# A change to a kernel

A Trainium2 kernel in raw Bass. Each change is traced through the code before it is run; then its result is given, and at the end why.

## The inputs

From the reference program:

~~~python
kernel_name = 'mk_conv_attn_hybrid_d2_conv_nchw384_r2_3d1904'
~~~

The reference program's inputs, by name, type and shape:

~~~text
x: float32 [16, 192, 32, 32]
L0_conv_ln_g: float32 [192, 32, 32]
L0_conv_ln_b: float32 [192, 32, 32]
L0_conv_wq_p: float32 [8, 24, 24]
L0_conv_bq_p: float32 [8, 24]
L0_conv_wq_d: float32 [192, 1, 3, 3]
L0_conv_bq_d: float32 [192]
L0_conv_wk_p: float32 [8, 24, 24]
L0_conv_bk_p: float32 [8, 24]
L0_conv_wk_d: float32 [192, 1, 3, 3]
L0_conv_bk_d: float32 [192]
L0_conv_wv_p: float32 [8, 24, 24]
L0_conv_bv_p: float32 [8, 24]
L0_conv_wv_d: float32 [192, 1, 3, 3]
L0_conv_bv_d: float32 [192]
L0_conv_alpha: float32 [8]
L0_conv_w_f: float32 [192, 192]
L0_conv_b_f: float32 [192]
L1_attn_W_qkv: float32 [576, 192]
L1_attn_W_proj: float32 [192, 192]
L1_attn_b_proj: float32 [192]
L1_ffn_gate_w: float32 [192, 4]
L1_ffn_gate_b: float32 [4]
L1_ffn_w1: float32 [4, 192, 768]
L1_ffn_b1: float32 [4, 768]
L1_ffn_w2: float32 [4, 768, 192]
L1_ffn_b2: float32 [4, 192]
~~~

## The kernel

This version passes the check below. Parts that the changes do not touch are left out, as marked.

~~~python
from contextlib import ExitStack
import concourse.bass as bass
from concourse import mybir
F32 = mybir.dt.float32
F32R = mybir.dt.float32r
BF16 = mybir.dt.bfloat16
I32 = mybir.dt.int32
U32 = mybir.dt.uint32
ALU = mybir.AluOpType
ACT = mybir.ActivationFunctionType
AX = mybir.AxisListType.X
NEG = -3.0e38
P = 128
BANK = 512
def hybrid_block_kernel(nc, x, ln_g, ln_b, conv_w, conv_bias_row, conv_taps, conv_bias, alpha_rows, w_f_t, b_f,
                        w_qkv_a, w_qkv_b, w_proj, w_proj_t, b_proj, gate_w_a, gate_w_b, gate_b, w1_a, w1_b, b1_t,
                        w2, b2, out):
    B, C, SH, SW = x.shape
    N = SH * SW
    NC = N // P
    HALF = C // 2
    NH, HC = conv_w.shape[1], conv_w.shape[0]
    HPH = NH // 2
    CM = conv_w.shape[2]
    PW = SW + 2
    XP = 1160
    SL = SH * PW
    TAPS = [3 * dy + dx for dy in range(3) for dx in range(3)]
    SHIFT = [PW * dy + dx for dy in range(3) for dx in range(3)]
    STACKS = [TAPS[:5], TAPS[5:]]
    KROWS = [(HC + 1) * len(s) for s in STACKS]
# ... lines 32 to 37 left out
    CB = C - P
    CE = C + E
# ... lines 40 to 45 stand in the diff
    NT = NBLK * J
    W1L = HID
    WL = 4 * W1L + J * 2 * C
    BL = J + C
    scratch = nc.dram_tensor("padded_scratch", [C, XP], F32, kind="Internal").ap()
    inside_taps = nc.dram_tensor("inside_taps", [len(TAPS), SL], F32, kind="Internal").ap()
# ... lines 52 to 56 left out
    with ExitStack() as ctx:
        base = (nc.sbuf_base + 31) // 32 * 32
        place = [0]
        def at(name, shape, dt, offset):
            return nc.alloc_sbuf_tensor_at(name, shape, dt, offset=base + offset)
# ... lines 62 to 66 left out
        def sb(name, shape, dt=F32):
            t = at(name, shape, dt, place[0])
            place[0] += size(shape, dt)
            return t
        def sb_split(name, shape):
            hi = sb(name + "_hi", shape, F32R)
            src = at(name + "_src", shape, F32, place[0])
# ... lines 74 to 77 left out
        RING = 4 * 2 * SL
        ring = [[at(f"ring{p}_{s}", [P, 2, SL], F32, (2 * p + s) * RING) for s in range(2)] for p in range(PAIRS)]
        x_sb = at("x_sb", [HALF, 2, N], F32, 2 * (PAIRS - 1) * RING)
        lng = at("lng", [HALF, 2, N], F32, 2 * PAIRS * RING)
        lnb = at("lnb", [HALF, 2, N], F32, 2 * PAIRS * RING + 4 * 2 * N)
        assert 2 * PAIRS * RING + 2 * 4 * 2 * N <= place[0]
        ident = sb("ident", [P, P])
# ... lines 85 to 98 stand in the diff
        bf_bc = sb("bf_bc", [P, CE])
        gcol = sb("gate_cols", [HALF, E])
# ... lines 101 to 112 stand in the diff
        before = sb("before", [P, E, E])
        before_k = sb("before_k", [P, NC, NC])
        opens = sb("opens", [P, NBLK // 2])
        minus_half = sb("minus_half", [P, 8])
# ... lines 117 to 125 stand in the diff
        tmv2 = sb("tmv2", [P, NC, 2])
        rstd2 = sb("rstd2", [P, 2, NC])
        mx = sb("mx", [P, NC, H])
        mx_far = sb("mx_far", [P, NC, H])
        mneg = [sb(f"mneg{g}", [P, NC, len(hs), 2], F32R) for g, hs in enumerate(GROUPS)]
# ... lines 131 to 150 left out
        R_T = place[0]
        T0 = sb("T0_hi", [P, N], F32R)
        T1 = sb("T1", [P, N], F32R)
        T2 = sb("T2_lo", [P, N], F32R)
        mrow = [at(f"mrow{g}", [2 * len(GROUPS[g]), N], F32R, R_T + 4096 * g) for g in range(3)]
# ... lines 156 to 167 stand in the diff
            return t
        gs, gx, gate, chosen, rank = (rt(name, [NC, E]) for name in "gs gx gate chosen rank".split())
        gcmp, geq = rt("gcmp", [NC, E, E]), rt("geq", [NC, E, E])
# ... lines 171 to 185 stand in the diff
        wp_src = [at(f"wp_src{i}", [P, C], F32, R + 65 * K + 768 * i) for i in range(4)]
        bp_src = at("bp_src", [P, 2], F32, R + 69 * K)
# ... lines 188 to 193 stand in the diff
        zeros = at("zeros", [P, TPC * C], F32, R + 48 * K)
# ... lines 195 to 214 left out
        def bank(b, n=1):
            return ps[:, b * BANK:(b + n) * BANK]
        def sem(name):
            return ctx.enter_context(nc.semaphore(name))
        def sems(text):
            return map(sem, text.split())
        conv_ps, qkT_ps, logit_ps, attnT_ps, mix_ps, y_ps = sems("conv_ps qkT_ps logit_ps attnT_ps mix_ps y_ps")
        lnT_ps, qk_ps, v_ps, s_ps, mT_ps, st_ps, p_used, o_ps, stat_ps, count_ps = sems(
# ... lines 223 to 241 stand in the diff
        cur_sb, bcur_sb, xT_ps, xT_hi, xT_lo, up_ps, gelu_sb, lo_sb, down_ps, acc_ps, y_acc, yrow_sb = sems(
            "cur_sb bcur_sb xT_ps xT_hi xT_lo up_ps gelu_sb lo_sb down_ps acc_ps y_acc yrow_sb")
        outT_ps, outs_sb, comb = sems("outT_ps outs_sb comb")
        xgt_ld = [sem(f"xgt_ld{n}") for n in range(3)]
        yrow_st = [sem(f"yrow_st{n}") for n in range(2)]
        got_ld = [sem(f"got_ld{n}") for n in range(2)]
        tt_ld = [sem(f"tt_ld{n}") for n in range(2)]
        out_st = [sem(f"out_st{n}") for n in range(2)]
# ... lines 250 to 252 left out
        def unpad_image(pool, i):
# ... lines 254 to 256 left out
            for h in range(2):
                nc.gpsimd.tensor_copy(xn[:, h, :].rearrange("p (a b) -> p a b", b=SW), interior(h)).then_inc(xn_flat, 1)
        def last_opened(i):
# ... lines 260 to 266 stand in the diff
            sp.dma_start(scratch.rearrange("(h p) l -> p h l", h=2), xpad[:, :, :]).then_inc(scr_w, 16)
            sp.wait_ge(scr_w, 16 * (i + 1))
            for p in range(PAIRS):
                for s, taps in enumerate(STACKS):
                    for j, tap in enumerate(taps):
                        src = scratch[2 * p * HC:2 * (p + 1) * HC, SHIFT[tap]:SHIFT[tap] + SL]
                        sp.dma_start(ring[p][s][HC * j:HC * (j + 1), :, :],
                                     src.rearrange("(h c) l -> c h l", c=HC)).then_inc(ring_ld[p], 16)
# ... lines 275 to 332 left out
        QK_ORDER = [(0, 0), (1, 0), (0, 1), (2, 0), (1, 1), (2, 1)]
# ... lines 334 to 342 left out
        COUNT_BANK = 7
        COUNT_COL = 0
# ... lines 345 to 357 left out
        LATE_USES = []
# ... lines 359 to 365 left out
        def _(sp):
# ... lines 367 to 370 left out
            sp.dma_start(wp_src[1][0:CB, :], w_proj[P:C, :]).then_inc(w_ld["proj"], 16)
            sp.dma_start(wp_src[2][0:P, :], w_proj_t[0:P, :]).then_inc(w_ld["proj"], 16)
            sp.dma_start(wp_src[3][0:CB, :], w_proj_t[P:C, :]).then_inc(w_ld["proj"], 16)
            sp.dma_start(bp_src[:, 0:1], b_proj[0:P].rearrange("(p a) -> p a", a=1)).then_inc(w_ld["proj"], 16)
# ... lines 375 to 383 stand in the diff
            sp.dma_start(ident_g[P - HALF:HALF, HALF:HALF + E], gate_w_b[0:CB, :]).then_inc(w_ld["gate"], 16)
            sp.dma_start(gw_bc[:, 0:P, :], gate_w_a.partition_broadcast(P)).then_inc(w_ld["gate"], 16)
            sp.dma_start(gw_bc[:, P:C, :], gate_w_b[0:CB, :].partition_broadcast(P)).then_inc(w_ld["gate"], 16)
            sp.wait_ge(setup_pool, 2)
            sp.dma_start(mask_scratch.rearrange("(a l) -> a l", a=1), inside[:, :]).then_inc(w_ld["inside"], 16)
            sp.wait_ge(w_ld["inside"], 16)
            for tap in TAPS:
                sp.dma_start(inside_taps[tap:tap + 1, :],
                             mask_scratch[SHIFT[tap]:SHIFT[tap] + SL].rearrange("(a l) -> a l", a=1)
# ... lines 393 to 405 stand in the diff
            sp.dma_start(wqa_src[:, :], w_qkv_a).then_inc(w_ld["qkv"], 16)
            sp.dma_start(wqb_src[:, :], w_qkv_b).then_inc(w_ld["qkv"], 16)
            sp.wait_ge(dram_written, 16 * len(TAPS))
            for p in range(PAIRS):
                for s, taps in enumerate(STACKS):
                    nt = len(taps)
# ... lines 412 to 501 left out
                sp.wait_ge(yrow_st[n], 16 * ((NBLK + 1 - n) // 2))
# ... lines 503 to 508 stand in the diff
            g.memset(wtap[1][:, :, :], 0.0).then_inc(setup_pool, 1)
            g.memset(zeros[:, :], 0.0)
            g.memset(inside[:, :], 0.0).then_inc(inside_zero, 1)
            pool.wait_ge(inside_zero, 1)
            g.memset(inside[:, 0:PW * (SH + 2)].rearrange("p (a b) -> p a b", b=PW)[:, 1:SH + 1, 1:SW + 1], 1.0
                     ).then_inc(setup_pool, 1)
# ... lines 515 to 517 left out
            g.memset(ones128[:, :], 1.0)
# ... lines 519 to 525 stand in the diff
            g.memset(nblk[:, :, :], 0.0)
            g.memset(last_blk[:, :], 0.0)
            g.memset(total_b[:, :], 0.0)
            g.iota(opens[:, :], [[BANK, NBLK // 2]], base=0, channel_multiplier=0, allow_small_or_imprecise_dtypes=True)
            g.memset(keep_q[:, :], 0.0).then_inc(setup_pool, 1)
            pool.wait_ge(setup_pool, 3)
            for m in (ident, ident_bf):
                g.affine_select(out=m[:, :], in_=m[:, :], compare_op=ALU.not_equal, fill=1.0, base=0,
                                pattern=[[-1, P]], channel_multiplier=1)
            g.affine_select(out=keep_q[:, :], in_=keep_q[:, :], compare_op=ALU.is_ge, fill=NEG, base=0,
                            pattern=[[-1, P]], channel_multiplier=1)
            g.affine_select(out=earlier[:, :], in_=earlier[:, :], compare_op=ALU.is_ge, fill=0.0, base=-1,
                            pattern=[[1, P]], channel_multiplier=-1)
            g.affine_select(out=before[:, :, :], in_=before[:, :, :], compare_op=ALU.is_ge, fill=1.0, base=0,
# ... lines 540 to 551 stand in the diff
            g.memset(KS[96:98, :, :].bitcast(F32), 1.0)
            g.iota(order_r[TP, :], [[1, NBLK]], base=0, channel_multiplier=0, allow_small_or_imprecise_dtypes=True)
            g.memset(d_expert[TP, 1:E], 1.0)
            g.memset(d_expert[TP, 0:1], float(1 - E))
            g.memset(tab_f[TP, :], float(E - 1)).then_inc(setup_pool, 1)
            pool.wait_ge(setup_pool, 6)
            def token_rstd(i, j):
                pool.wait_ge(veps, 2 * i + j + 1)
                ch = slice(TPC * j, TPC * (j + 1))
                g.tensor_tensor(rstd[:, 1, ch], rstd[:, 0, ch], minus_half[:, 0:TPC], ALU.pow).then_inc(rstd_sb, 1)
            def token_rstd2(i, j):
                pool.wait_ge(veps2, 2 * i + j + 1)
                ch = slice(TPC * j, TPC * (j + 1))
                g.tensor_tensor(rstd2[:, 1, ch], rstd2[:, 0, ch], minus_half[:, 0:TPC], ALU.pow).then_inc(rstd2_sb, 1)
            def no_later_keys(i, d):
# ... lines 567 to 569 left out
                g.affine_select(out=first, in_=first, compare_op=ALU.is_ge, fill=0.0, base=0,
                                pattern=[[0, 2], [1, P]], channel_multiplier=-1).then_inc(causal_sb, 1)
# ... lines 572 to 635 left out
        def _(dve):
            v = nc.vector
            links = [0]
            def link(ins):
                links[0] += 1
                ins.then_inc(chain, 1)
                dve.wait_ge(chain, links[0])
# ... lines 643 to 660 left out
            def gain(i, h):
                if i == 0 and h == 0:
                    dve.wait_ge(w_ld["ln"], 32)
                v.scalar_tensor_tensor(out=x_sb[:, h, :], in0=x_sb[:, h, :], scalar=img[:, 0:1],
                                       in1=lng[:, h, :], op0=ALU.subtract, op1=ALU.mult).then_inc(xg_sb, 1)
            def shift(i, h):
# ... lines 667 to 672 left out
                rows = lambda a: a.rearrange("p (a b) -> p a b", b=SW)
                v.scalar_tensor_tensor(out=interior(h), in0=rows(x_sb[:, h, :]), scalar=img[:, 5:6],
                                       in1=rows(lnb[:, h, :]), op0=ALU.mult, op1=ALU.add).then_inc(xn_sb, 1)
            for q in range(4):
                stats(0, q)
# ... lines 678 to 683 stand in the diff
            for k, rows in enumerate((P, CB)):
                v.tensor_copy(bp_row[0:rows, k, :], bp_src[0:rows, k:k + 1].to_broadcast([rows, P])
                              ).then_inc(setup_dve, 1)
            variance(0, 4)
            for h in range(2):
# ... lines 689 to 695 stand in the diff
            v.tensor_copy(w2pb[:, 0:C], bank(1)[0:CB, 0:C])
# ... lines 697 to 703 stand in the diff
                link(v.tensor_copy(hi[:, :], src[:, :]))
                link(v.tensor_tensor(lo[:, :], src[:, :], hi[:, :].bitcast(F32), ALU.subtract))
            dve.wait_ge(w_ld["gate"], 96)
            dve.wait_ge(setup_pool, 6)
            def gate_columns(of, rows):
                link(v.tensor_tensor(gtmp[0:rows, :, :], of[:, 0:C].unsqueeze(1).to_broadcast([rows, E, C]),
# ... lines 710 to 735 stand in the diff
            def channel_attention(i, f):
# ... lines 737 to 744 stand in the diff
                if k % TPC:
                    v.bn_aggr(mv[:, k - 1, :], tstat[:, k - 1, :])
                link(ins)
                if k % TPC == TPC - 1:
                    link(v.bn_aggr(mv[:, k, :], tstat[:, k, :]))
                    ch = slice(k - TPC + 1, k + 1)
                    v.tensor_scalar(veps_of[:, 0, ch], mv[:, ch, 1], 1e-5, None, ALU.add).then_inc(signal, 1)
# ... lines 752 to 766 left out
            def low_qk(i, n):
                f, nh = QK_ORDER[n]
# ... lines 769 to 937 left out
            def route(i, step):
                if step == 0:
                    gating(i)
                    second_normed(i, 0)
                if step == 1:
                    second_normed(i, 1)
                if step == 2:
                    routing(i)
                    gate_weights(i)
                if step == 3:
                    row_ranks(i)
                    open_blocks(i)
                if step == 4:
                    block_rows(i)
                    slots(i)
# ... lines 953 to 968 stand in the diff
                        token_stats(i, k - 1, y_sb, k, tmv, rstd, veps)
                    if k == TPC + 2:
                        normed(i, 0)
                token_stats(i, NC - 1, y_sb, NC, tmv, rstd, veps)
# ... lines 973 to 993 left out
                def split(n):
                    hi, lo, src = splits[n]
# ... lines 996 to 1024 left out
                    second_stats(i, k)
                for k in range(TPC, NC):
# ... lines 1027 to 1033 stand in the diff
                dve.wait_ge(gelu_sb, n + 1)
                v.tensor_tensor(g_lo[:, n % 2, :], g32[:, n % 2, :], g_hi[:, n % 2, :].bitcast(F32),
# ... lines 1036 to 1044 left out
            def answer(r, pair):
# ... lines 1046 to 1053 left out
                for tt in (2 * pair, 2 * pair + 1):
                    dve.wait_ge(y_acc, TPC * r + tt + 1)
                    ins = v.tensor_tensor(y_sb2[r % 2][:, tt, :], bank(acc_bank(r, tt))[:, C:2 * C],
# ... lines 1057 to 1087 left out
            for pair in range(2):
                answer(NBLK - 1, pair)
            for u in range(len(UNITS)):
                if finish_block(u) >= NBLK:
                    for kk, a in TERMS:
                        combine(u, kk, a)
# ... lines 1094 to 1118 stand in the diff
            def high_channels(i, j):
                for b, dst in ((4 + 2 * j, T0), (5 + 2 * j, T1)):
                    act.wait_ge(lnT_ps, 4 * i + b - 3)
                    a.activation(dst[:, BANK * j:BANK * (j + 1)], bank(b), ACT.Copy).then_inc(T_hi, 1)
            def values_out(i, k):
                act.wait_ge(v_ps, NC * i + k + 1)
                a.activation(v_sb[:, k, :], bank(4 + k % 4)[:, 0:C], ACT.Copy).then_inc(v_done, 1)
            def maxima_row(i, g, half):
                act.wait_ge(mT_ps, ND2 * i + QC * g + half + 1)
                cols = slice(BANK * half, BANK * (half + 1))
                a.activation(mrow[g][:, cols], bank(schedule(i).bank["maxima", g, half])[0:2 * len(GROUPS[g]), :],
                             ACT.Copy).then_inc(mrow_sb, 1)
                act.wait_ge(mrow_sb, ND2 * i + QC * g + half + 1)
# ... lines 1132 to 1134 left out
            def half_out(i, g, c):
                act.wait_ge(p_used, NS * i + half_done(g, c))
                half = slice(64 * c, 64 * (c + 1))
# ... lines 1138 to 1151 stand in the diff
                    if n == QK_FIRST:
                        high_channels(i, 1)
                    f, nh = QK_ORDER[n]
                    act.wait_ge(qk_ps, NQ * i + n + 1)
                    a.activation(QKh[:, f, BANK * nh:BANK * (nh + 1)], bank(n % 4), ACT.Copy).then_inc(qk_hi, 1)
# ... lines 1157 to 1216 left out
        def _(pe):
            t = nc.tensor
            pe.wait_ge(setup_pool, 5)
# ... lines 1220 to 1222 left out
            pe.wait_ge(setup_dve, 3)
            wa, wb, wta, wtb = wp_src[0], wp_src[1][0:CB, :], wp_src[2], wp_src[3][0:CB, :]
            for b, rows, la, lb in ((0, P, wa[:, 0:P], wb[:, 0:P]), (1, CB, wa[:, P:C], wb[:, P:C]),
                                    (3, P, bp_row[:, 0, :], bp_row[0:CB, 1, :])):
                t.matmul(bank(b)[0:rows, 0:C], la, wta[:, :], start=True, stop=False)
                last = t.matmul(bank(b)[0:rows, 0:C], lb, wtb, start=False, stop=True)
            last.then_inc(setup_pe, 1)
# ... lines 1230 to 1277 stand in the diff
                         start=True, stop=False, skip_group_check=True)
                t.matmul(o[:, C:CE], xn[:, 0, P * k:P * (k + 1)], gcol[:, :], start=False, stop=False,
                         skip_group_check=True)
                t.matmul(o[:, HALF:CE], xn[:, 1, P * k:P * (k + 1)], ident_g[:, :], start=False, stop=False,
                         skip_group_check=True)
                t.matmul(o[:, 0:CE], vp[:, 0, P * k:P * (k + 1)], mix[:, 0, :], start=False, stop=False,
                         skip_group_check=True)
            def last_heads(i, k):
                t.matmul(bank(k % 4)[:, 0:CE], vp[:, 1, P * k:P * (k + 1)], mix[:, 1, :], start=False, stop=True,
                         skip_group_check=True).then_inc(y_ps, 1)
            def norm_transposes(i, j):
                pe.wait_ge(xhat_sb, NC * i + TPC * (j + 1))
# ... lines 1290 to 1295 left out
            def queries_keys(i, n):
                f, nh = QK_ORDER[n]
# ... lines 1298 to 1379 left out
            def values(i, s):
# ... lines 1381 to 1389 left out
                for row0, w_of in ((0, lambda h: v_sb[:, kb, D * h:D * (h + 1)]), (64, lambda h: ones128[:, 0:D])):
                    for j, h in enumerate(GROUPS[g]):
                        last = t.matmul(bank(6 + c)[row0 + D * j:row0 + D * (j + 1), off:BANK], w_of(h),
                                        PT[:, 2 * (s % 4) + j, 0:w], start=first, stop=end,
                                        skip_group_check=True)
                last.then_inc(p_used, 1)
            def output_projection(i, k):
# ... lines 1397 to 1399 left out
                if k % TPC >= 2:
                    pe.wait_ge(o_sb, NC * i + k - 1)
                o = bank(out_bank(k))[:, 0:CE]
                t.matmul(o, aTa[:, P * k:P * (k + 1)], w2pa[:, :], start=True, stop=False)
                t.matmul(o, aTb[:, P * k:P * (k + 1)], w2pb[:, :], start=False, stop=True).then_inc(o_ps, 1)
            def counts(i):
                pe.wait_ge(rowsum_sb, i + 1)
                pe.wait_ge(o_sb, NC * (i + 1))
                o = bank(COUNT_BANK)[:, COUNT_COL:COUNT_COL + 2 * E]
                t.matmul(o[:, 0:E], earlier[:, :], rowsum[:, :], start=True, stop=True, skip_group_check=True)
# ... lines 1410 to 1437 stand in the diff
                        pe.wait_ge(y_sb, NC * i + k - 3)
# ... lines 1439 to 1560 left out
    nh, hc = a["L0_conv_bq_p"].shape
# ... lines 1562 to 1565 left out
    conv_w = per_kind([a[f"L0_conv_w{k}_p"].transpose(2, 0, 1) for k in kinds])
    conv_bias_row = per_kind([a[f"L0_conv_b{k}_p"] for k in kinds])
    conv_taps = per_kind([a[f"L0_conv_w{k}_d"].reshape(nh, hc, 9).transpose(2, 0, 1) for k in kinds])
    conv_bias = np.ascontiguousarray(per_kind([a[f"L0_conv_b{k}_d"].reshape(nh, hc) for k in kinds]).T)
    alpha_rows = np.ascontiguousarray(np.repeat(a["L0_conv_alpha"], hc).reshape(2, -1).T)
# ... lines 1571 to 1597 left out
~~~

## The check

Each version is built for the chip and then run in the instruction-level simulator with its race detector on. The run must end, and the outputs must be finite and agree with the reference within bounds. A version can fail by a data race, a semaphore race, a deadlock, NaN or inf, wrong values, a read of memory that it has not written, or a refusal by the build. The simulator fills memory that was never written with NaN and refuses most reads of bytes that still belong to an earlier tile.

## Change 1, to the kernel above

~~~diff
--- before.py
+++ after.py
@@ -40,6 +40,9 @@
     QC = N // BANK
     TPC = BANK // P
     PAIRS = NH // 2
+    W = 32
+    ROUNDS = [("pair", p) for p in range(PAIRS)] + [("values", f) for f in range(2)]
+    NR = len(ROUNDS)
     assert (N, C, CB, QC, HC * NH) == (1024, 192, 64, 2, C) and KROWS[0] <= P
     NBLK = 2 * B * N // BANK + E - 1
     OPENED = 2 * N // BANK
@@ -85,14 +88,14 @@
         slot = sb("slot", [P, 2, B * NC], U32)
         share = sb("share", [P, 2, B * NC])
         U = place[0]
-        wconv = [sb(f"wconv{s}", [P, NH, CM]) for s in range(2)]
+        wconv = [sb(f"wconv{s}", [P, NH, 3 * W]) for s in range(2)]
         wb_all = at("wb_all", [P, E, BL], F32, U)
         TAB = U + size([P, E, BL], F32)
         tab = at("tab", [1, NBLK + 1], I32, TAB)
         assert TAB + size([1, NBLK + 1], I32) <= place[0]
         wqa_hi, wqa_lo, wqa_src = sb_split("wqkv_a", [P, 3 * C])
         wqb_hi, wqb_lo, wqb_src = sb_split("wqkv_b", [P, 3 * C])
-        wf_t = sb("wf_t", [HALF, 2, CE])
+        wf_t = sb("wf_t", [2 * W, PAIRS, CE])
         w2pa = sb("wproj2_a", [P, CE])
         w2pb = sb("wproj2_b", [CB, CE])
         b2p_bc = sb("bproj2_bc", [P, CE])
@@ -101,12 +104,12 @@
         ident_g = sb("ident_gate", [HALF, HALF + E])
         gtotal = sb("gate_total", [P, E])
         gb_bc = sb("gate_b_bc", [P, E])
-        convb = sb("convb", [CM, NH])
-        ralpha = sb("ralpha", [HALF, 2])
+        convb = sb("convb", [P, NR])
+        ralpha = sb("ralpha", [P, 2])
         ident_r = sb("ident_r", [P, P], F32R)
         ident_bf = sb("ident_bf", [P, P], BF16)
         keep_q = sb("mask_rows_q", [P, P], BF16)
-        block_mask = sb("block_mask", [HALF, HALF])
+        block_mask = sb("block_mask", [P, 2 * W])
         ones_avg = sb("ones_avg", [HALF, HALF])
         earlier = sb("earlier", [P, P])
         ones128 = sb("ones128", [P, P])
@@ -117,9 +120,9 @@
         pstat = sb("pstat", [HALF, 4, 6])
         pmv = sb("pmv", [HALF, 2])
         img = sb("img", [HALF, 8])
-        lm = sb("lm", [HALF, 2, HALF])
-        mix = sb("mix", [HALF, 2, CE])
-        sm = sb("sm", [HALF, 8])
+        lm = sb("lm", [P, 2, 2 * W])
+        mix = sb("mix", [P, 2, CE])
+        sm = sb("sm", [P, 8])
         tstat = sb("tstat", [P, NC, 6])
         tmv = sb("tmv", [P, NC, 2])
         rstd = sb("rstd", [P, 2, NC])
@@ -156,12 +159,12 @@
         R = place[0]
         K = 1024
         QS = at("QS", [P, H, N], F32R, R)
-        qkt = at("qkt", [P, NC, 2, C], F32, R)
+        qkt = at("qkt", [P, NC, PAIRS, P], F32, R)
         xhat = at("xhat", [P, NC, 2 * P], F32, R)
         aTa = at("aTa", [P, N], F32, R)
         aTb = at("aTb", [CB, N], F32, R + 4 * K)
         xhat2 = at("xhat2", [P, NC, C], F32, R + 16 * K)
-        routed_at = [R + 12 * K]
+        routed_at = [R + 48 * K]
         def rt(name, shape):
             t = at(name, [P] + shape, F32, routed_at[0])
             routed_at[0] += size([P] + shape, F32)
@@ -171,15 +174,15 @@
         gsum, rowsum = rt("gsum", [NC, 4]), rt("rowsum", [E])
         cand, pick = rt("cand", [2, NC, E]), rt("pick", [2, NC])
         opened, seg = rt("opened", [E, NBLK // 2]), rt("seg", [8, E])
-        assert routed_at[0] <= R + 16 * K
-        attn_t = at("attn_t", [HALF, 2, HALF], F32, R + 22 * K)
+        assert routed_at[0] <= R + 52 * K
+        attn_t = at("attn_t", [2 * W, 2, P], F32, R + 22 * K)
         KS = at("KS", [P, H, N], F32R, R + 24 * K)
-        qkve = [at(f"qkve{s}", [CM, N], F32, R + 34 * K + 4 * K * s) for s in range(2)]
+        qk_pair = [at(f"qk_pair{s}", [P, N], F32, R_T + 4 * K * s) for s in range(2)]
         QKh = at("QKh", [P, 3, N], F32R, R + 48 * K)
         QKl = at("QKl", [P, 3, N], F32R, R + 60 * K)
         unscaled = [at(f"unscaled{g}", [P, BANK], F32, R + (48 + 2 * g) * K) for g in range(2)]
         sums = [at(f"sums{g}", [P, BANK], F32, R + (52 + 2 * g) * K) for g in range(2)]
-        vp = at("vp", [HALF, 2, N], F32, R + 54 * K)
+        vp = at("vp", [P, 2, N], F32, R + 54 * K)
         PT = at("PT", [P, 8, BANK], F32, R + 56 * K)
         A_END = R + 72 * K
         assert base + A_END <= nc.sbuf_usable_end, (base + A_END, nc.sbuf_usable_end)
@@ -188,6 +191,7 @@
         bp_row = at("bp_row", [P, 2, P], F32, R + 70 * K)
         bpb = at("bpb", [P, C], F32, R + 71 * K)
         wtap = [at(f"wtap{s}", [P, NH, CM], F32, R + 54 * K + 3 * K * s) for s in range(2)]
+        mask_wide = at("mask_wide", [P, P], F32, R + 68 * K)
         inside = at("inside", [1, XP], F32, R + 60 * K)
         gw_bc = at("gate_w_bc", [P, C, E], F32, R + 51 * K)
         gtmp = at("gate_products", [P, E, C], F32, R)
@@ -223,19 +227,19 @@
             "lnT_ps qk_ps v_ps s_ps mT_ps st_ps p_used o_ps stat_ps count_ps")
         conv_sb, e_sb, mix_sb, T_hi, qk_hi, v_done, mrow_sb, p_sb, unscaled_sb, gexp_sb = sems(
             "conv_sb e_sb mix_sb T_hi qk_hi v_done mrow_sb p_sb unscaled_sb gexp_sb")
-        chain, qkT_sb, lm_sb, attn_sb, attnT_sb, y_sb, veps, xhat_sb, T_lo, qk_lo, mx_sb, mneg_sb, at_sb, o_sb = sems(
-            "chain qkT_sb lm_sb attn_sb attnT_sb y_sb veps xhat_sb T_lo qk_lo mx_sb mneg_sb at_sb o_sb")
+        chain, qkT_sb, qkT_sb2, lm_sb, attn_sb, attnT_sb, y_sb, veps, xhat_sb, T_lo, qk_lo, mx_sb, mneg_sb, at_sb, o_sb = sems(
+            "chain qkT_sb qkT_sb2 lm_sb attn_sb attnT_sb y_sb veps xhat_sb T_lo qk_lo mx_sb mneg_sb at_sb o_sb")
         veps2, xhat2_sb, gsub, rowsum_sb, count_sb, slot_sb, table_sb = sems(
             "veps2 xhat2_sb gsub rowsum_sb count_sb slot_sb table_sb")
         xstat, img_veps, xg_sb, xn_sb, xn_flat, causal_sb, rstd_sb, rstd2_sb, tb_sb, img_rstd = sems(
             "xstat img_veps xg_sb xn_sb xn_flat causal_sb rstd_sb rstd2_sb tb_sb img_rstd")
         ring_ld = [sem(f"ring_ld{p}") for p in range(PAIRS)]
-        v_dma = [sem(f"v_dma{p}") for p in range(2)]
         stack_ld = [sem(f"stack_ld{n}") for n in range(4)]
         m_ld = [[sem(f"m_ld{g}_{half}") for half in range(QC)] for g in range(len(GROUPS))]
         x_ld, scr_w, t_st, sent, cleared, dram_written = sems("x_ld scr_w t_st sent cleared dram_written")
         w_ld = {k: sem("w_ld_" + k) for k in "conv small proj qkv ln inside mask gate zero w1a w1b w2 bias".split()}
-        setup_pool, inside_zero, setup_dve, setup_pe, w_split = sems("setup_pool inside_zero setup_dve setup_pe w_split")
+        setup_pool, inside_zero, mask_rows, setup_dve, setup_pe, w_split = sems(
+            "setup_pool inside_zero mask_rows setup_dve setup_pe w_split")
         RING_LOADS = 16 * len(TAPS)
         STACK_LOADS = 16 * 6
         SENT = 16 * 2 * NC
@@ -260,7 +264,7 @@
             return min(OPENED * (i + 1) + E - 1, NBLK) - 1
         def load_image(sp, i):
             if i:
-                sp.wait_ge(conv_ps, NH * i)
+                sp.wait_ge(conv_ps, NR * i)
             sp.dma_start(x_sb[:, :, :], x[i].rearrange("(h p) a b -> p h (a b)", h=2)).then_inc(x_ld, 16)
         def load_windows(sp, i):
             sp.wait_ge(xn_sb, 2 * (i + 1))
@@ -375,9 +379,6 @@
             sp.dma_start(bp_src[0:CB, 1:2], b_proj[P:C].rearrange("(p a) -> p a", a=1)).then_inc(w_ld["proj"], 16)
             sp.dma_start(bpb[:, :], b_proj.partition_broadcast(P)).then_inc(w_ld["proj"], 16)
             sp.dma_start(bf_bc[:, 0:C], b_f.partition_broadcast(P)).then_inc(w_ld["small"], 16)
-            sp.dma_start(convb[:, :], conv_bias).then_inc(w_ld["small"], 16)
-            sp.dma_start(wf_t[:, :, 0:C], w_f_t.rearrange("(h p) o -> p h o", h=2)).then_inc(w_ld["small"], 16)
-            sp.dma_start(ralpha[:, :], alpha_rows).then_inc(w_ld["small"], 16)
             sp.dma_start(gb_bc[:, :], gate_b.partition_broadcast(P)).then_inc(w_ld["gate"], 16)
             sp.dma_start(gcol[:, :], gate_w_a[0:HALF, :]).then_inc(w_ld["gate"], 16)
             sp.dma_start(ident_g[0:P - HALF, HALF:HALF + E], gate_w_a[HALF:P, :]).then_inc(w_ld["gate"], 16)
@@ -393,13 +394,25 @@
                              ).then_inc(dram_written, 16)
             sp.dma_start(zero_rows.rearrange("(p k) c -> p (k c)", k=TPC), zeros[:, :]).then_inc(w_ld["zero"], 16)
             sp.wait_ge(setup_pool, 1)
+            for j in range(2):
+                sp.dma_start(convb[W * j:W * j + HC, 0:PAIRS], conv_bias[0:HC, j:NH:2],
+                             allow_slow_non_contiguous=True).then_inc(w_ld["small"], 16)
+                sp.dma_start(convb[W * (2 + j):W * (2 + j) + HC, 0:PAIRS], conv_bias[W:W + HC, j:NH:2],
+                             allow_slow_non_contiguous=True).then_inc(w_ld["small"], 16)
+                sp.dma_start(wf_t[W * j:W * j + HC, :, 0:C],
+                             w_f_t.rearrange("(q j d) o -> j d q o", q=PAIRS, j=2)[j]).then_inc(w_ld["small"], 16)
+            for j in range(HPH):
+                sp.dma_start(convb[W * j:W * j + HC, PAIRS:NR], conv_bias[2 * W:2 * W + HC, j:NH:HPH],
+                             allow_slow_non_contiguous=True).then_inc(w_ld["small"], 16)
+                sp.dma_start(ralpha[W * j:W * j + HC, :], alpha_rows[HC * j:HC * (j + 1), :]
+                             ).then_inc(w_ld["small"], 16)
             for s, taps in enumerate(STACKS):
                 nt = len(taps)
                 for j, tap in enumerate(taps):
-                    sp.dma_start(wconv[s][HC * j:HC * (j + 1), :, :], conv_w).then_inc(w_ld["conv"], 16)
+                    sp.dma_start(wconv[s][HC * j:HC * (j + 1), :, 0:CM], conv_w).then_inc(w_ld["conv"], 16)
                     sp.dma_start(wtap[s][HC * j:HC * (j + 1), :, :],
                                  conv_taps[tap].partition_broadcast(HC)).then_inc(w_ld["conv"], 16)
-                sp.dma_start(wconv[s][HC * nt:HC * nt + nt, :, :],
+                sp.dma_start(wconv[s][HC * nt:HC * nt + nt, :, 0:CM],
                              conv_bias_row.partition_broadcast(nt)).then_inc(w_ld["conv"], 16)
                 sp.dma_start(wtap[s][HC * nt:HC * nt + nt, :, :],
                              conv_taps[taps[0]:taps[0] + nt]).then_inc(w_ld["conv"], 16)
@@ -503,6 +516,9 @@
         @block.gpsimd
         def _(pool):
             g = nc.gpsimd
+            g.memset(convb[:, :], 0.0)
+            g.memset(wf_t[:, :, :], 0.0)
+            g.memset(ralpha[:, :], 1.0)
             g.memset(wconv[0][:, :, :], 0.0)
             g.memset(wconv[1][:, :, :], 0.0)
             g.memset(wtap[0][:, :, :], 0.0)
@@ -519,7 +535,7 @@
             g.memset(earlier[:, :], 1.0)
             g.memset(before[:, :, :], 0.0)
             g.memset(before_k[:, :, :], 0.0)
-            g.memset(block_mask[:, :], 0.0)
+            g.memset(mask_wide[:, :], 0.0)
             g.memset(ident[:, :], 0.0)
             g.memset(ident_bf[:, :], 0.0)
             g.memset(held[:, :], 0.0)
@@ -540,12 +556,15 @@
                             pattern=[[-1, E], [1, E]], channel_multiplier=0)
             g.affine_select(out=before_k[:, :, :], in_=before_k[:, :, :], compare_op=ALU.is_ge, fill=1.0, base=0,
                             pattern=[[-1, NC], [1, NC]], channel_multiplier=0)
-            bm = block_mask[:, :].rearrange("p (h c) -> p h c", c=HC)
+            bm = mask_wide[:, :].rearrange("p (h c) -> p h c", c=W)
             g.affine_select(out=bm, in_=bm, compare_op=ALU.is_ge, fill=NEG, base=0,
-                            pattern=[[-HC, HPH], [0, HC]], channel_multiplier=1).then_inc(setup_pool, 1)
+                            pattern=[[-W, P // W], [0, W]], channel_multiplier=1).then_inc(setup_pool, 1)
             pool.wait_ge(setup_pool, 4)
+            g.affine_select(out=bm, in_=bm, compare_op=ALU.is_ge, fill=NEG, base=W - 1,
+                            pattern=[[W, P // W], [0, W]], channel_multiplier=-1).then_inc(mask_rows, 1)
+            pool.wait_ge(mask_rows, 1)
             g.affine_select(out=bm, in_=bm, compare_op=ALU.is_ge, fill=NEG, base=HC - 1,
-                            pattern=[[HC, HPH], [0, HC]], channel_multiplier=-1).then_inc(setup_pool, 1)
+                            pattern=[[0, P // W], [-1, W]], channel_multiplier=0).then_inc(setup_pool, 1)
             image_rstd(pool, 0)
             pool.wait_ge(setup_pool, 5)
             pool.wait_ge(img_rstd, 1)
@@ -678,6 +697,7 @@
             partition_mean(0)
             dve.wait_ge(setup_pool, 5)
             v.tensor_copy(ident_g[:, 0:HALF], ident[0:HALF, 0:HALF])
+            v.tensor_tensor(block_mask[:, :], mask_wide[:, 0:2 * W], mask_wide[:, 2 * W:P], ALU.max)
             v.tensor_copy(ident_r[:, :], ident[:, :]).then_inc(setup_dve, 1)
             deviation(0, 4)
             dve.wait_ge(w_ld["proj"], 16 * 7)
@@ -689,7 +709,7 @@
                 gain(0, h)
             for h in range(2):
                 shift(0, h)
-            dve.wait_ge(w_ld["small"], 16 * 4)
+            dve.wait_ge(w_ld["small"], 16 * 15)
             link(v.reciprocal(ralpha[:, :], ralpha[:, :]))
             dve.wait_ge(setup_pe, 1)
             v.tensor_copy(w2pa[:, 0:C], bank(0)[:, 0:C])
@@ -697,7 +717,7 @@
             link(v.tensor_tensor(b2p_bc[:, 0:C], bank(3)[:, 0:C], bpb[:, :], ALU.add))
             dve.wait_ge(w_ld["conv"], 16 * (2 * len(TAPS) + 4))
             for s in range(2):
-                ins = v.tensor_tensor(wconv[s][:, :, :], wconv[s][:, :, :], wtap[s][:, :, :], ALU.mult)
+                ins = v.tensor_tensor(wconv[s][:, :, 0:CM], wconv[s][:, :, 0:CM], wtap[s][:, :, :], ALU.mult)
             ins.then_inc(setup_dve, 1)
             dve.wait_ge(w_ld["qkv"], 32)
             for hi, lo, src in ((wqa_hi, wqa_lo, wqa_src), (wqb_hi, wqb_lo, wqb_src)):
@@ -710,26 +730,26 @@
                                      gw_bc[0:rows, :, :].rearrange("p c e -> p e c"), ALU.mult))
                 link(v.tensor_reduce(of[:, C:CE], gtmp[0:rows, :, :], AX, ALU.add))
             def fold_gate(step):
-                if step < 2:
-                    gate_columns(wf_t[:, step, :], HALF)
+                if step == 0:
+                    for p in range(PAIRS):
+                        gate_columns(wf_t[:, p, :], 2 * W)
+                if step == 1:
+                    gate_columns(bf_bc, P)
                 if step == 2:
-                    gate_columns(bf_bc, P)
+                    gate_columns(w2pa, P)
                 if step == 3:
-                    gate_columns(w2pa, P)
+                    gate_columns(w2pb, CB)
                 if step == 4:
-                    gate_columns(w2pb, CB)
-                if step == 5:
                     gate_columns(b2p_bc, P)
                     link(v.tensor_reduce(gtotal[:, :], gw_bc[:, :, :].rearrange("p c e -> p e c"), AX, ALU.add))
-            for step in range(6):
+            for step in range(5):
                 fold_gate(step)
-            def conv_qk(i, h):
-                dve.wait_ge(qkT_ps, NH * i + h + 1)
-                src = bank(4 + h % 2).rearrange("p (k j c) -> p k j c", j=2, c=32)[:, :, :, 0:HC]
-                v.tensor_copy(qkt[:, :, :, HC * h:HC * (h + 1)], src).then_inc(qkT_sb, 1)
+            def conv_qk(i, p):
+                dve.wait_ge(qkT_ps, 2 * (PAIRS * i + p) + 1)
+                v.tensor_copy(qkt[:, 0:TPC, p, :], bank(4).rearrange("p (k c) -> p k c", c=P)).then_inc(qkT_sb, 1)
             def channel_logits(i, f):
                 dve.wait_ge(logit_ps, 2 * i + f + 1)
-                link(v.scalar_tensor_tensor(out=lm[:, f, :], in0=bank(6 + f)[0:HALF, 0:HALF],
+                link(v.scalar_tensor_tensor(out=lm[:, f, :], in0=bank(6 + f)[:, 0:2 * W],
                                             scalar=ralpha[:, f:f + 1], in1=block_mask[:, :],
                                             op0=ALU.mult, op1=ALU.add))
                 v.tensor_reduce(sm[:, f:f + 1], lm[:, f, :], AX, ALU.max, negate=True).then_inc(lm_sb, 1)
@@ -737,8 +757,9 @@
                 dve.wait_ge(e_sb, 2 * i + f + 1)
                 link(v.reciprocal(sm[:, 4 + f:5 + f], sm[:, 2 + f:3 + f]))
                 v.tensor_scalar(lm[:, f, :], lm[:, f, :], sm[:, 4 + f:5 + f], None, ALU.mult).then_inc(attn_sb, 1)
+            def transposed_attention(i, f):
                 dve.wait_ge(attnT_ps, 2 * i + f + 1)
-                v.tensor_copy(attn_t[:, f, :], bank(6 + f)[0:HALF, P:P + HALF]).then_inc(attnT_sb, 1)
+                v.tensor_copy(attn_t[:, f, :], bank(6 + f)[0:2 * W, P:2 * P]).then_inc(attnT_sb, 1)
             def token_stats(i, k, done, count, mv, veps_of, signal):
                 dve.wait_ge(done, NC * i + count)
                 ins = v.bn_stats(tstat[:, k, :], t_sb[:, k, 0:C])
@@ -953,16 +974,27 @@
                 if step == 5:
                     block_table(i)
             for i in range(B):
-                for h in range(NH):
-                    conv_qk(i, h)
-                    if h == HPH:
-                        channel_logits(i, 0)
-                    if h == HPH + 1:
-                        channel_attention(i, 0)
-                    if i:
-                        route(i - 1, h)
+                conv_qk(i, 0)
+                if i:
+                    route(i - 1, 0)
+                conv_qk(i, 1)
+                if i:
+                    route(i - 1, 1)
+                    route(i - 1, 2)
+                conv_qk(i, 2)
+                if i:
+                    route(i - 1, 3)
+                channel_logits(i, 0)
+                channel_attention(i, 0)
+                conv_qk(i, 3)
+                transposed_attention(i, 0)
+                if i:
+                    route(i - 1, 4)
                 channel_logits(i, 1)
                 channel_attention(i, 1)
+                if i:
+                    route(i - 1, 5)
+                transposed_attention(i, 1)
                 for k in range(NC):
                     channel_mixed(i, k)
                     if k:
@@ -1027,7 +1059,7 @@
                     attended(i, k)
                 for k in range(TPC, NC):
                     second_stats(i, k)
-            for step in range(NH):
+            for step in range(6):
                 route(B - 1, step)
             finish_table()
             def low_part(n):
@@ -1094,25 +1126,26 @@
         @block.scalar
         def _(act):
             a = nc.scalar
-            def conv_out(i, h):
-                act.wait_ge(conv_ps, NH * i + h + 1)
-                if h >= 2:
-                    act.wait_ge(qkT_ps, NH * i + h - 1)
-                    act.wait_ge(v_dma[h % 2], 16 * (NH * i + 2 * (h // 2)) // 2)
-                if i == 0 and h == 0:
-                    act.wait_ge(w_ld["small"], 64)
-                a.activation(qkve[h % 2][:, :], bank(2 * (h % 2), 2)[0:CM, :], ACT.Identity,
-                             bias=convb[:, h:h + 1]).then_inc(conv_sb, 1)
-                act.wait_ge(conv_sb, NH * i + h + 1)
-                act.dma_start(vp[HC * (h % HPH):HC * (h % HPH + 1), h // HPH, :],
-                              qkve[h % 2][64:64 + HC, :]).then_inc(v_dma[h % 2], 16)
+            def conv_out(i, r):
+                kind, n = ROUNDS[r]
+                act.wait_ge(conv_ps, NR * i + r + 1)
+                if kind == "pair" and n >= 2:
+                    act.wait_ge(qkT_ps, 2 * (PAIRS * i + n - 1))
+                if i == 0 and r == 0:
+                    act.wait_ge(w_ld["small"], 16 * 15)
+                dst = qk_pair[n % 2][:, :] if kind == "pair" else vp[:, n, :]
+                a.activation(dst, bank(2 * (r % 2), 2), ACT.Identity, bias=convb[:, r:r + 1]).then_inc(conv_sb, 1)
+            def conv_qk(i, p):
+                act.wait_ge(qkT_ps, 2 * (PAIRS * i + p) + 2)
+                a.activation(qkt[:, TPC:NC, p, :], bank(5).rearrange("p (k c) -> p k c", c=P), ACT.Copy
+                             ).then_inc(qkT_sb2, 1)
             def channel_exp(i, f):
                 act.wait_ge(lm_sb, 2 * i + f + 1)
                 a.activation(lm[:, f, :], lm[:, f, :], ACT.Exp, bias=sm[:, f:f + 1],
                              accum_out=sm[:, 2 + f:3 + f]).then_inc(e_sb, 1)
             def mixing(i, f):
                 act.wait_ge(mix_ps, 2 * i + f + 1)
-                a.activation(mix[:, f, :], bank(6 + f)[0:HALF, 2 * P:2 * P + CE], ACT.Copy).then_inc(mix_sb, 1)
+                a.activation(mix[:, f, :], bank(6 + f)[:, 2 * P:2 * P + CE], ACT.Copy).then_inc(mix_sb, 1)
             def gate_exp(i):
                 act.wait_ge(gsub, i + 1)
                 a.activation(gx[:, :, :], gs[:, :, :], ACT.Exp).then_inc(gexp_sb, 1)
@@ -1138,14 +1171,21 @@
                 a.activation(unscaled[g][half, :], bank(6 + c)[0:64, :], ACT.Copy)
                 a.activation(sums[g][half, :], bank(6 + c)[64:P, :], ACT.Copy).then_inc(unscaled_sb, 1)
             for i in range(B):
-                for h in range(NH):
-                    conv_out(i, h)
-                    if h == HPH + 1:
-                        channel_exp(i, 0)
-                    if i and h == 1:
-                        gate_exp(i - 1)
+                conv_out(i, 0)
+                conv_out(i, 1)
+                conv_qk(i, 0)
+                if i:
+                    gate_exp(i - 1)
+                conv_out(i, 2)
+                conv_qk(i, 1)
+                conv_out(i, 3)
+                conv_qk(i, 2)
+                channel_exp(i, 0)
+                conv_out(i, 4)
+                conv_qk(i, 3)
                 mixing(i, 0)
                 channel_exp(i, 1)
+                conv_out(i, 5)
                 mixing(i, 1)
                 high_channels(i, 0)
                 for n in range(NQ):
@@ -1230,48 +1270,60 @@
             pe.wait_ge(setup_dve, 4)
             pe.wait_ge(w_ld["mask"], 16 * 2 * PAIRS)
             pe.wait_ge(img_veps, 1)
-            def conv(i, h):
-                p = h // 2
-                if h % 2 == 0:
-                    pe.wait_ge(ring_ld[p], RING_LOADS * (i + 1))
-                if h >= 2:
-                    pe.wait_ge(conv_sb, NH * i + h - 1)
+            def conv(i, r):
+                kind, n = ROUNDS[r]
+                if kind == "pair":
+                    pe.wait_ge(ring_ld[n], RING_LOADS * (i + 1))
+                    tiles = [(2 * n + j % 2, W * (j // 2)) for j in range(4)]
+                else:
+                    tiles = [(HPH * n + j, 2 * W) for j in range(4)]
+                if r >= 2:
+                    pe.wait_ge(conv_sb, NR * i + r - 1)
                 elif i:
                     pe.wait_ge(o_sb, NC * (i - 1) + TPC)
                     pe.wait_ge(p_sb, NS * i)
                 for nh in range(QC):
                     for s in range(2):
-                        rhs = ring[p][s][0:KROWS[s], h % 2, :].rearrange(
-                            "p (a b) -> p a b", b=PW)[:, SH // QC * nh:SH // QC * (nh + 1), 0:SW]
-                        last = t.matmul(bank(2 * (h % 2) + nh)[0:CM, :], wconv[s][0:KROWS[s], h, :], rhs,
-                                        start=s == 0, stop=s == 1)
+                        for j, (h, c0) in enumerate(tiles):
+                            rhs = ring[h // 2][s][0:KROWS[s], h % 2, :].rearrange(
+                                "p (a b) -> p a b", b=PW)[:, SH // QC * nh:SH // QC * (nh + 1), 0:SW]
+                            last = t.matmul(bank(2 * (r % 2) + nh)[W * j:W * (j + 1), :],
+                                            wconv[s][0:KROWS[s], h, c0:c0 + W], rhs,
+                                            start=s == 0, stop=s == 1, skip_group_check=True)
                 last.then_inc(conv_ps, 1)
-            def conv_transposes(i, h):
-                pe.wait_ge(conv_sb, NH * i + h + 1)
-                if h >= 2:
-                    pe.wait_ge(qkT_sb, NH * i + h - 1)
-                for k in range(NC):
-                    last = t.transpose(bank(4 + h % 2)[:, 64 * k:64 * k + 56],
-                                       qkve[h % 2][0:56, P * k:P * (k + 1)], ident[0:56, 0:56])
-                last.then_inc(qkT_ps, 1)
+            def conv_transposes(i, p):
+                pe.wait_ge(conv_sb, NR * i + p + 1)
+                for half, read in enumerate((qkT_sb, qkT_sb2)):
+                    if p:
+                        pe.wait_ge(read, PAIRS * i + p)
+                    for kk in range(TPC):
+                        k = TPC * half + kk
+                        last = t.transpose(bank(4 + half)[:, P * kk:P * (kk + 1)],
+                                           qk_pair[p % 2][:, P * k:P * (k + 1)], ident[:, :])
+                    last.then_inc(qkT_ps, 1)
             def channel_products(i, f):
-                ch = slice(HALF * f, HALF * (f + 1))
                 if i and f == 0:
                     pe.wait_ge(o_sb, NC * i)
                 if i and f == 1:
                     pe.wait_ge(count_sb, i)
-                pe.wait_ge(qkT_sb, NH * i + HPH * (f + 1))
+                pe.wait_ge(qkT_sb, PAIRS * i + 2 * (f + 1))
+                pe.wait_ge(qkT_sb2, PAIRS * i + 2 * (f + 1))
                 for k in range(NC):
-                    last = t.matmul(bank(6 + f)[0:HALF, 0:HALF], qkt[:, k, 1, ch], qkt[:, k, 0, ch],
-                                    start=k == 0, stop=k == NC - 1)
+                    for j in range(2):
+                        last = t.matmul(bank(6 + f)[2 * W * j:2 * W * (j + 1), 0:2 * W], qkt[:, k, 2 * f + j, 2 * W:P],
+                                        qkt[:, k, 2 * f + j, 0:2 * W], start=k == 0, stop=k == NC - 1,
+                                        skip_group_check=True)
                 last.then_inc(logit_ps, 1)
             def attention_transpose(i, f):
                 pe.wait_ge(attn_sb, 2 * i + f + 1)
-                t.transpose(bank(6 + f)[0:HALF, P:P + HALF], lm[:, f, :], ident[0:HALF, 0:HALF]).then_inc(attnT_ps, 1)
+                t.transpose(bank(6 + f)[0:2 * W, P:2 * P], lm[:, f, :], ident[:, :]).then_inc(attnT_ps, 1)
             def mixing(i, f):
                 pe.wait_ge(attnT_sb, 2 * i + f + 1)
-                t.matmul(bank(6 + f)[0:HALF, 2 * P:2 * P + CE], attn_t[:, f, :], wf_t[:, f, :],
-                         start=True, stop=True).then_inc(mix_ps, 1)
+                for j in range(2):
+                    last = t.matmul(bank(6 + f)[2 * W * j:2 * W * (j + 1), 2 * P:2 * P + CE],
+                                    attn_t[:, f, 2 * W * j:2 * W * (j + 1)], wf_t[:, 2 * f + j, :],
+                                    start=True, stop=True, skip_group_check=True)
+                last.then_inc(mix_ps, 1)
             def input_and_first_heads(i, k):
                 o = bank(k % 4)
                 t.matmul(o[:, 0:HALF], xn[:, 0, P * k:P * (k + 1)], ident[0:HALF, 0:HALF],
@@ -1410,28 +1462,32 @@
                 t.matmul(o[:, E:2 * E], ones128[:, :], rowsum[:, :], start=True, stop=True, skip_group_check=True
                          ).then_inc(count_ps, 1)
             for i in range(B):
-                for h in range(NH):
-                    conv(i, h)
-                    if h:
-                        conv_transposes(i, h - 1)
-                    if h == HPH + 1:
-                        channel_products(i, 0)
-                    if i and h == HPH:
-                        counts(i - 1)
-                    if h == HPH + 2:
-                        attention_transpose(i, 0)
-                    if h == HPH + 3:
-                        mixing(i, 0)
-                conv_transposes(i, NH - 1)
+                conv(i, 0)
+                conv(i, 1)
+                conv_transposes(i, 0)
+                conv(i, 2)
+                conv_transposes(i, 1)
+                conv(i, 3)
+                if i:
+                    counts(i - 1)
+                conv_transposes(i, 2)
+                channel_products(i, 0)
+                conv(i, 4)
+                conv_transposes(i, 3)
+                attention_transpose(i, 0)
+                mixing(i, 0)
                 channel_products(i, 1)
+                conv(i, 5)
                 pe.wait_ge(mix_sb, 2 * i + 1)
                 pe.wait_ge(xn_flat, 2 * (i + 1))
-                for p in range(2):
-                    pe.wait_ge(v_dma[p], 16 * NH // 2 * (i + 1))
                 for k in range(4):
+                    if k % 2 == 0:
+                        pe.wait_ge(conv_sb, NR * i + 5 + k // 2)
                     input_and_first_heads(i, k)
-                attention_transpose(i, 1)
-                mixing(i, 1)
+                    if k == 0:
+                        attention_transpose(i, 1)
+                    if k == 1:
+                        mixing(i, 1)
                 pe.wait_ge(mix_sb, 2 * i + 2)
                 for k in range(NC):
                     if k >= 4:
~~~

### Trace

1. Hunks in diff order.
   - Constants: W=32, ROUNDS (pairs 0..3, then values 0,1), NR=6.
   - Shapes: `wconv` 96 columns; `wf_t` [64,4,CE]; `convb` [P,6]; `ralpha`, `block_mask`, `lm`, `mix`, `sm` on 128 partitions.
   - Placement: `qkt` 16K at R; routed tiles R+12K to R+48K; `attn_t` [64,2,128]; `qk_pair` at R_T; `vp` on 128 rows; `mask_wide` at R+68K.
   - Semaphores: `qkT_sb2` and `mask_rows` added, `v_dma` removed.
   - SP: `conv_ps` wait uses NR; small loads moved and split.
   - Pool: three memsets and a third mask select.
   - DVE: mask fold, gate folding in 5 steps, half copies, reordered loop.
   - ACT: whole-bank rounds, half copies, reordered loop.
   - PE: column-tiled convolution, 128-wide transposes, paired products and mixing, reordered loop.

2. Head placement. The 96 rows of HALF hold HPH=4 heads, so HC=24 and NH=8. `CM` is 88 (old values rows 64:88). Pair round n, j=0..3: head 2n+j%2, column 32*(j//2), giving q0,q1,k0,k1. `convb[W*j]` takes `conv_bias[0:HC, j:NH:2]` and `convb[W*(2+j)]` takes the k rows: heads match. Values round f puts head 4f+j at row 32j; the bias slice `j:NH:HPH` gives heads j and j+4. `ralpha` row block j, column f is alpha head 4f+j; logits row block b of f comes from pair 2f+b//2, head 4f+b. All agree.

3. Padding. `wconv` columns 88:96 come from the Pool memset. Columns 24:32 come from host `conv_w`, whose padding lines are left out. Pad q columns are masked anyway. Pad k rows yield a finite softmax with at least 24 allowed columns, and they meet v pads (88:96, zero weight, zero bias). So `vp` pad rows are 0 and `mix` pad rows are finite. `wf_t` pad rows are memset 0.

4. Mask. Selects give p-32h>=0, then 31+32h-p>=0, then 23-c>=0. Folding the two 64-column halves by max leaves 0 at column block b%2. Order: first select raises `setup_pool` to 4, the second `mask_rows`, the third `setup_pool` to 5, each waited for. DVE waits 5. The total of 6 is preserved.

5. Small loads: 1 + 2*3 + 4*2 = 15, matching `16 * 15` in both waits. Could a memset land after its DMA? SP has waited `setup_pool` 2, raised by a later Pool instruction. An instruction's completion needs all eight cores, per the Trainium skill on GPSIMD, and each core works in order. Ordered.

6. Setup overlaps. `mask_wide` spans 68K..68.5K; `wp_src[3]` ends at 68K and `bp_src` starts at 69K. ACT may write `qkt[:, TPC:NC, 0, :]` while DVE still uses `gtmp` at R..R+3K. The ACT half starts at 4*4*128*4 = 8K. Disjoint; DVE writes its own half after folding.

7. Region moves. `qkt` is 8*4*128*4 = 16384 bytes, ending where `xhat2` starts. `xhat2` ends at 22K, where `attn_t` (1K) begins. `KS[96:98]` is set once to 1.0; no new 128-row tile lies in 24K..48K, since `qk_pair` went to R_T. There it shares bytes with T0 and T1, both rewritten on all rows from full banks by `high_channels`. Writes for image i wait `conv_ps`, issued after PE's reads of image i-1; matmuls complete in order. The `mrow` DMA waits are left out, but scores depend on them.
   - `vp` shares bytes with `sums[1]` and PT. Round 4 follows `channel_products(i,0)`, which waits `o_sb` NC*i.
   - Routed tiles at 48K..52K share bytes with `unscaled`, read by DVE before routing, and QKh, written after DVE has gone through route 5. Any expert-phase tile placed there is in lines left out.

8. Convolution banks. Four column tiles per bank interleave, start at s=0, add at s=1. The PSUM page gives a `first_mm` reach of bank x written quadrants, so tile j=1 does not clear tile j=0. Round r waits `conv_sb` NR*i+r-1, the finish of round r-2 in the same banks. Round 5 waits for 4 finished rounds in image 0. Values rounds read rings 0..3, loaded already; the next `x_sb` load waits 6*i.

9. Transposes. Each pair raises `qkT_ps` twice: DVE waits 2(4i+p)+1 for bank 4, ACT +2 for bank 5. For p=1, PE waits each reader for 1 in image 0; for p=3, 3. `qk_pair` reuse at n=2 waits `qkT_ps` 2, pair 0 complete; at n=3, 4. Operands are [128,128] with full `ident`. First use of banks 4 and 5 in image i comes after `p_sb` and `o_sb` waits in `conv(i,0)`.

10. Products: outputs [64j..64j+64, 0:64], separate quadrant pairs. `attn_t` is [64,128] in columns 128:256; mixing uses columns 256:452 with K=64, and fills all 128 rows of `mix`. f=0 waits both copies at 2, f=1 at 4. The order in `lm` stays k rows, q columns, as before.

11. Deadlock, image i≥1. PE runs conv0, conv1, T0, conv2, T1, conv3, counts, T2, CP0, conv4, T3, attnT0, mix0, CP1, conv5. DVE does qk0, route0, qk1, route1, route2, then waits T2. Does counts need something from route 3? `rowsum_sb` is raised in lines left out; steps 0..2 are the only ones DVE can have finished. If `row_ranks` raised it, PE and DVE would block each other. Both orders fit the passing code, where counts came after T3 and DVE could reach route 3. The printed lines do not settle it; routing plus gate_weights is a natural producer, and route 2 was placed straight before that wait.
   - Onward: ACT gate_exp needs route0 and precedes co2; T1 needs only co1 and qk0. CP0 then logits0, cexp0, attn0; T3 needs co3 and the qk2 copies. mix0 needs transposed_attention 0, after qk3, available since T3 precedes attnT0. CP1 needs `count_sb`, with route 3 already before logits1. ACT co4 has conv4; cexp1 has logits1; co5 has conv5.

12. Output start. k=0 waits `conv_sb` +5 (banks 0,1 read, `vp` half 0 written); k=2 waits +6 before banks 2,3. attnT1 needs attn1, mix1 needs transposed_attention 1; neither depends on k≥2. `last_heads` comes after the +6 wait and `mix_sb` 2i+2. The removed `v_dma` waits are replaced by `conv_sb`.

13. Space: growth is about +512 (wconv), +1568 (wf_t), -384 (lm, mask), roughly 1.7 KB. The total cannot be formed from printed lines. Semaphore count is unchanged.

14. No printed line yields a fault. The riskiest accesses are `qk_pair` over T0/T1, closed by PE order behind `conv_ps`, and the new `vp` write by ACT, closed by `conv_sb` +5/+6. Residual risk lies in the unseen raise of `rowsum_sb` and in what else uses R+48K. The forecast is that the version passes.

Verdict before the run: it passes the check (chance of passing: 73 in 100).

### Result

The version passed the check. It also gave the right result on a Trainium2 chip.

## Why change 1 passed

A near version failed with a data race:

~~~text
RaceCondition: Single-core race (core 0)
READ(inside_173) without proper synchronization with prior op WRITE(mask_wide_172) which is Pool instruction #22, but this READ is only synchronized with Pool instructions through #14. The current op is SDMA packets on HWDGE queue of SP (qSPDynamicHW) engines 0 (#17 on engine 0).
Prior Instruction I-2090 :  PL Memset out=[dt.float32@mask_wide_172_set:[[128, 128], [1, 128]]] mode=Const constant=0 
[cut]
~~~

From that version to this one:

~~~diff
--- before.py
+++ after.py
@@ -192,5 +192,5 @@
         bpb = at("bpb", [P, C], F32, R + 71 * K)
         wtap = [at(f"wtap{s}", [P, NH, CM], F32, R + 54 * K + 3 * K * s) for s in range(2)]
-        mask_wide = at("mask_wide", [P, P], F32, R + 65 * K - 512)
+        mask_wide = at("mask_wide", [P, P], F32, R + 68 * K)
         inside = at("inside", [1, XP], F32, R + 60 * K)
         gw_bc = at("gate_w_bc", [P, C, E], F32, R + 51 * K)
~~~

The place that could most easily have broken is the scratch placement of the new `mask_wide`. `inside` is [1, 1160] fp32 at R + 61440, so its 4640 bytes end at R + 66080. The near version put `mask_wide` at `R + 65 * K - 512`, which is R + 66048, so 32 bytes of partition 0 were shared.

The message names the pair: the SP DMA reading `inside`, and the Pool memset of `mask_wide`, instruction #22. SP waits only `setup_pool` 2, raised by the memset of ones into `inside`. The later `g.memset(mask_wide[:, :], 0.0)` waits for nothing from that DMA, so it may overwrite bytes being read. The message puts the ordering at Pool #14.

At `R + 68 * K` the mask covers R + 69632 to R + 70144. `wp_src[3]` ends exactly at R + 69632 and `bp_src` begins at R + 70656, so it meets none of those three tiles. The address alone provides the protection; the missing order between memset and DMA remains, over disjoint bytes.

The deciding rule, that a write sharing bytes with a DMA's read must be ordered with it, is shown by the message. The Trainium skill agrees that unsynced concurrent access to the same memory is a real hazard. The near version on a chip: not run.

The trace in hindsight. The forecast was right. Step 6 came nearest: it places `mask_wide` at 68K..68.5K between `wp_src[3]` and `bp_src`, both correct. It does not compare the mask with `inside`, which ends at R + 66080, the neighbour in the near version's race.

Several rest on unprinted lines. The line that sets E, behind 256:452 in step 10 and +1568 in step 13, is not printed. Step 3 relies on host weights, step 7 on the `mrow` waits and other tiles at R + 48K, and step 11 on who raises `rowsum_sb`.

The pass settles step 11's doubt: a producer in route 3 would have blocked PE at `counts` and DVE at `conv_qk(i, 2)`. The simulator reported no race on the moved tiles.

To carry over. When a new setup tile is placed by hand among scratch tiles, compute the end byte of every neighbour, one-partition tiles included, and check which DMA may still be reading them when the new tile's first memset runs.
